# Two stacked fp32 cross-attention layers with text and image-prompt keys

A Trainium2 kernel in Tile, and a series of changes to it. Each change is traced through the code, then its result is given.

The kernel walks 16 turns (4 batches of 4 row tiles) in 80 groups of four heads, and each group has eight stops. The tensor engine forms layer 0's scores one group ahead; the vector, scalar and GpSimd engines turn them into the `es` tiles, and each `Unit` multiplies a head pair by values and context blocks in seven products. Layer 0's exponentials, layer 1, the output projections and the next batch's projections are queued as Python callables in `l1`, `pend`, `sub`, `late`, `proj` and `ew`, and each stop issues at most a few of them. Tiles come from pools with a fixed number of slots per tag, matmuls keep program order, and the framework derives all semaphores from the order in which the code touches each tile. A closing loop drains what is left after the last group.

## The inputs

The reference program's inputs, by name, type and shape:

~~~text
x: float32 [4, 512, 320]
ctx_2048: float32 [4, 1024, 512]
fside_S_0: float32 [512]
L0_xattn_W_q: float32 [320, 320]
L0_xattn_W_k: float32 [512, 320]
L0_xattn_W_v: float32 [512, 320]
L0_xattn_W_k_ip: float32 [512, 320]
L0_xattn_W_v_ip: float32 [512, 320]
L0_xattn_W_out: float32 [320, 320]
L0_xattn_b_out: float32 [320]
L1_xattn_Wq: float32 [320, 320]
L1_xattn_Wk: float32 [320, 512]
L1_xattn_Wv: float32 [320, 512]
L1_xattn_Wk_ip: float32 [320, 512]
L1_xattn_Wv_ip: float32 [320, 512]
L1_xattn_Wo: float32 [320, 320]
L1_xattn_bo: float32 [320]
~~~

## The kernel

This version passes the check below.

~~~python
from collections import deque
from contextlib import ExitStack
import numpy as np
import concourse.bacc as bacc
import concourse.bass as bass
import concourse.tile as tile
from concourse import mybir
from concourse._compat import with_exitstack
from concourse.bass_utils import run_bass_kernel_spmd
from concourse.masks import make_identity
F32 = mybir.dt.float32
AF = mybir.ActivationFunctionType
ALU = mybir.AluOpType
AX = mybir.AxisListType
PSUM = bass.MemoryType.PSUM
DRAM = bass.MemoryType.DRAM
P = 128
B, S, C = 4, 512, 320
T, E = 1024, 512
H, D = 20, 16
NIP = 4
NTXT0 = T - NIP
NTXT1 = 77
ST = S // P
TT = T // P
EC = E // P
CK = ((0, 128), (128, 128), (256, 64))
NC = len(CK)
HG = H // 4
TURNS = [(b, s) for b in range(B) for s in range(ST)]
R_TXT, R_IP, R_ALL, KR = 16, 17, 18, 19
NP = H // 2
NQ = ST * HG
QT = 256
V0W = D + NIP + 1
V1W = D + 1
V1P = H * V1W + 15
V1Q = 4 * V1W + 15
EH = E // 2
WIN = EH + V0W
TH = TT // 2
NEVER = -1e30
ZW = 32
ATTN_SCALE = 0.25
SEM_SCALE = 0.5
EPS2 = 1e-24
@with_exitstack
def xattn_pair(ctx_stack: ExitStack, tc: tile.TileContext, a: dict, out: bass.AP):
    nc = tc.nc
    def pool(name, bufs, **kw):
        return ctx_stack.enter_context(tc.tile_pool(name=name, bufs=bufs, **kw))
    cst = pool("cst", 1)
    big = pool("big", 1)
    wts = pool("wts", 2)
    ep = pool("ep", 8)
    e1p = pool("e1p", 6)
    st2 = pool("st2", 2)
    st3 = pool("st3", 3)
    dr = pool("dr", 3, space=DRAM)
    ps_sc = pool("ps_sc", 2, space=PSUM)
    ps_qs = pool("ps_qs", 1, space=PSUM)
    ps_tp = pool("ps_tp", 1, space=PSUM)
    def mm(out, lhsT, rhs, start, stop, on=False):
        tc.keep_in_program_order(nc.tensor.matmul(out, lhsT=lhsT, rhs=rhs, start=start, stop=stop, skip_group_check=on))
    def tr(out, in_, ident):
        tc.keep_in_program_order(nc.tensor.transpose(out, in_, ident))
    ending = [False]
    idle = [True]
    turn_of = [0]
    def tp(name):
        turn_of[0] += 1
        if idle[0] and turn_of[0] % 4:
            return ps_qs.tile([P, 512], F32, tag=f"qs{turn_of[0] % 4 - 1}", name=name)
        return ps_tp.tile([P, 512], F32, tag="tp", name=name)
    copies = [0]
    def evac(o, i):
        copies[0] += 1
        if copies[0] % 2:
            nc.vector.tensor_copy(o, i)
        else:
            nc.scalar.copy(o, i)
    ident = cst.tile([P, P], F32, name="ident")
    make_identity(nc, ident)
    kq = [[cst.tile([P, T], F32, name=f"kq{l}_{i}") for i in range(1 + l)] for l in range(2)]
    qq = [[cst.tile([P, P], F32, name=f"qq{l}_{i}") for i in range(1 + l)] for l in range(2)]
    nmz = [cst.tile([P, P], F32, name=f"nmz_{i}") for i in range(2)]
    zz = cst.tile([P, ZW], F32, name="zz")
    xv = {n: cst.tile([P, TH, V0W + EH + V0W], F32, name=f"xv_{n}") for n in ("11", "21", "t3", "t4")}
    xs = {n: cst.tile([P, TH, EH], F32, name=f"xs_{n}") for n in ("22", "t1", "t2")}
    own = cst.tile([H * NIP, H, D], F32, name="own")
    mask = cst.tile([P, TT + 1], F32, name="mask")
    last = cst.tile([P, 2], F32, name="last")
    drop = cst.tile([P, 1], F32, name="drop")
    wq = [cst.tile([P, NC, C], F32, name=f"wq{i}") for i in range(2)]
    wo0 = cst.tile([P, NC, C], F32, name="wo0")
    wo1 = cst.tile([P, NC, C], F32, name="wo1")
    bo = [cst.tile([P, C], F32, name=f"bo{i}") for i in range(2)]
    spat = cst.tile([P, ST], F32, name="spat")
    def load_chunks(t, name):
        for c, (c0, n) in enumerate(CK):
            nc.sync.dma_start(t[:n, c, :], a[name][c0 : c0 + n, :])
    def load_x(b, s, ns, pl, tag):
        t = pl.tile([P, ns, C], F32, tag=tag, name=f"{tag}_{b}_{s}")
        nc.sync.dma_start(t, a["x"][b, s * P : (s + ns) * P, :].rearrange("(t p) c -> p t c", p=P))
        return t
    recent = []
    def load_w(b, *names):
        for k, t in recent:
            if k == (b, names):
                return t
        t = wts.tile([P, EC, C + NIP], F32, tag="w", name=f"{'_'.join(names)}_{b}_{len(recent)}_{turn_of[0]}")
        for i, name in enumerate(names):
            src = a[name].rearrange("(n p) c -> p n c", p=P)
            if len(names) == 1:
                nc.sync.dma_start(t[:, :, 0:C], src)
            else:
                nc.sync.dma_start(t[:, :, i * 64 : i * 64 + 64], src[:, :, 2 * P : C])
        if names == ("L0_xattn_W_v",):
            nc.gpsimd.tensor_copy(t[:, :, C:], ipnT[:, :, b * NIP : (b + 1) * NIP])
        recent.append(((b, names), t))
        del recent[:-2]
        return t
    for w in (*wq, wo0, wo1):
        nc.vector.memset(w[64:, NC - 1, :], 0.0)
    load_chunks(wq[0], "L0_xattn_W_q")
    nc.scalar.dma_start(bo[0], a["L0_xattn_b_out"].partition_broadcast(P))
    nc.vector.memset(zz, 0.0)
    for i in range(2):
        nc.vector.memset(qq[1][i], 0.0)
        nc.vector.memset(nmz[i], 0.0)
    nc.gpsimd.memset(kq[1][0], 1.0)
    for r in range(4):
        rows = kq[1][0][32 * r : 32 * r + 32, :]
        for row, lo, hi in ((R_IP, 0, NTXT1), (R_TXT, NTXT1, T)):
            nc.gpsimd.affine_select(out=rows[:, lo:hi], in_=rows[:, lo:hi], compare_op=ALU.not_equal, fill=0.0,
                                    base=-row, pattern=[[0, hi - lo]], channel_multiplier=1)
    nc.vector.tensor_copy(kq[1][1], kq[1][0])
    nc.gpsimd.memset(last, 1.0)
    nc.gpsimd.memset(last[:, 1:2], -1.0)
    nc.gpsimd.affine_select(out=last, in_=last, compare_op=ALU.is_ge, fill=0.0, base=P - NIP - 1,
                            pattern=[[0, 2]], channel_multiplier=-1)
    nc.gpsimd.memset(drop, 0.0)
    nc.gpsimd.affine_select(out=drop, in_=drop, compare_op=ALU.is_ge, fill=NEVER, base=P - NIP - 1,
                            pattern=[[0, 1]], channel_multiplier=-1)
    for n in ("21", "t4"):
        nc.gpsimd.memset(xv[n], 0.0)
    nc.gpsimd.memset(xs["22"], 0.0)
    nc.gpsimd.memset(mask, 1.0)
    nc.gpsimd.affine_select(out=mask[:, 0:1], in_=mask[:, 0:1], compare_op=ALU.is_ge, fill=0.0, base=NTXT1 - 1,
                            pattern=[[0, 1]], channel_multiplier=-1)
    nc.gpsimd.affine_select(out=mask[:, 1:2], in_=mask[:, 1:2], compare_op=ALU.is_ge, fill=0.0, base=-NTXT1,
                            pattern=[[0, 1]], channel_multiplier=1)
    nc.gpsimd.memset(own, 1.0)
    nc.gpsimd.affine_select(out=own, in_=own, compare_op=ALU.is_ge, fill=0.0, base=0,
                            pattern=[[-NIP, H], [0, D]], channel_multiplier=1)
    nc.gpsimd.affine_select(out=own, in_=own, compare_op=ALU.is_ge, fill=0.0, base=NIP - 1,
                            pattern=[[NIP, H], [0, D]], channel_multiplier=-1)
    ipnT = cst.tile([P, EC, B * NIP], F32, name="ipnT")
    def normalised_ip():
        ipraw = st2.tile([B * NIP, E], F32, tag="pc", name="ipraw")
        for b in range(B):
            nc.scalar.dma_start(ipraw[b * NIP : (b + 1) * NIP, :], a["ctx_2048"][b, NTXT0:T, :])
        ipsq = st2.tile([B * NIP, E], F32, tag="pc", name="ipsq")
        ipn = cst.tile([B * NIP, 1], F32, name="ipn")
        nc.scalar.activation(ipsq, ipraw, AF.Square, accum_out=ipn)
        nc.vector.tensor_scalar(ipn, ipn, EPS2, None, ALU.max)
        ipl = cst.tile([B * NIP, 1], F32, name="ipl")
        nc.scalar.activation(ipl, ipn, AF.Sqrt)
        ipr = cst.tile([B * NIP, 1], F32, name="ipr")
        nc.vector.reciprocal(ipr, ipl)
        nc.vector.tensor_scalar(ipsq, ipraw, ipr, None, ALU.mult)
        pt = tp("pt_ipn")
        for e in range(EC):
            tr(pt[:, e * 16 : (e + 1) * 16], ipsq[:, e * P : (e + 1) * P], ident[:16, :16])
        nc.vector.tensor_copy(ipnT.rearrange("p e n -> p (e n)"), pt[:, 0 : EC * 16])
    class Batch:
        pass
    def zero_below(t):
        nc.gpsimd.memset(t[64:, NC - 1, :], 0.0)
        return t
    def transposed_x(src, ns, name, tag):
        n = ns * P
        t = zero_below(big.tile([P, NC, n], F32, tag=tag, name=name))
        def part(chunks):
            pt = tp(f"pt_{name}_{chunks[0]}")
            for k, c in enumerate(chunks):
                c0, m = CK[c]
                for j in range(ns):
                    tr(pt[:m, k * n + j * P : k * n + (j + 1) * P], src[:, j, c0 : c0 + m], ident)
            k = len([c for c in chunks if c < NC - 1])
            if k:
                evac(t[:, 0:k, :], pt[:, 0 : k * n].rearrange("p (c s) -> p c s", c=k))
            if NC - 1 in chunks:
                evac(t[:64, NC - 1, :], pt[:64, k * n : (k + 1) * n])
        return t, [lambda c=c: part(c) for c in (((0, 1), (2,)) if ns == 2 else ((0, 1, 2),))]
    def queries(t, ns, w, dst, name, tag):
        n = ns * P
        o = st2.tile([P, NC, n], F32, tag=tag, name=f"qs_{name}")
        def part(chunks):
            pt = tp(f"pt_{name}_{chunks[0]}")
            for k, c in enumerate(chunks):
                c0, m = CK[c]
                for i in range(NC):
                    mm(pt[:m, k * n : (k + 1) * n], w[:, i, c0 : c0 + m], t[:, i, :], i == 0, i == NC - 1)
            k = len([c for c in chunks if c < NC - 1])
            if k:
                nc.vector.tensor_scalar(o[:, 0:k, :], pt[:, 0 : k * n].rearrange("p (c s) -> p c s", c=k), ATTN_SCALE, None,
                                        ALU.mult)
            if NC - 1 in chunks:
                nc.vector.tensor_scalar(o[:64, NC - 1, :], pt[:64, k * n : (k + 1) * n], ATTN_SCALE, None, ALU.mult)
                nc.sync.dma_start(dst[0 : 2 * P, :].rearrange("(c p) s -> p c s", p=P), o[:, 0:2, :])
                nc.sync.dma_start(dst[2 * P : C, :], o[:64, NC - 1, :])
        return [lambda c=c: part(c) for c in (((0, 1), (2,)) if ns == 2 else ((0, 1, 2),))]
    def projections(b):
        z = Batch()
        z.kd = [dr.tile([C, T], F32, tag=f"k{l}", name=f"kd{l}_{b}") for l in range(2)]
        z.v0d = dr.tile([P, TT, H * V0W], F32, tag="v0", name=f"v0d_{b}")
        z.v1d = dr.tile([P, TT + 1, V1P], F32, tag="v1", name=f"v1d_{b}")
        z.q0d = dr.tile([C, S], F32, tag="q0", name=f"q0d_{b}")
        z.q1d = {}
        z.td = [dr.tile([P, TH, EH], F32, tag=f"t{i}", name=f"td{i}_{b}") for i in range(4)]
        z.xr = {}
        steps = []
        def quarter(n):
            tiles = (n, n + TH)
            box = {}
            def buffer(tag, shape):
                pl = big if b else ep if tag == "raw" else e1p
                return pl.tile(shape, F32, tag=tag if b else {"raw": "e0", "cT": "e1"}[tag], name=f"{tag}_{b}_{n}")
            def load():
                box["raw"] = buffer("raw", [P, 2, E])
                for i, t in enumerate(tiles):
                    nc.sync.dma_start(box["raw"][:, i, :], a["ctx_2048"][b, t * P : (t + 1) * P, :])
                box["cT"] = buffer("cT", [P, EC, QT])
            def turn(half):
                if half == 0:
                    load()
                pt = tp(f"pt_cT_{b}_{n}_{half}")
                for e in range(2):
                    ee = 2 * half + e
                    for i in range(2):
                        tr(pt[:, e * QT + i * P : e * QT + (i + 1) * P], box["raw"][:, i, ee * P : (ee + 1) * P], ident)
                evac(box["cT"][:, 2 * half : 2 * half + 2, :].rearrange("p e t -> p (e t)"), pt)
            def sums():
                x = [[box["raw"][:, i, k * EH : (k + 1) * EH] for k in range(2)] for i in range(2)]
                t = [st2.tile([P, 2, EH], F32, tag="vst", name=f"sums{k}_{b}_{n}") for k in range(2)]
                (t1, t2), (t3, t4) = [(u[:, 0, :], u[:, 1, :]) for u in t]
                one, minus = (last[:, 0:1], last[:, 1:2]) if n == TH - 1 else (1.0, -1.0)
                nc.vector.tensor_tensor(t1, x[0][1], x[0][0], ALU.subtract)
                nc.vector.scalar_tensor_tensor(t2, x[1][1], one, t1, ALU.mult, ALU.subtract)
                nc.vector.scalar_tensor_tensor(t3, x[1][1], minus, x[0][1], ALU.mult, ALU.add)
                nc.vector.scalar_tensor_tensor(t4, x[1][0], one, t2, ALU.mult, ALU.subtract)
                for i in range(4):
                    nc.sync.dma_start(z.td[i][:, n, :], t[i // 2][:, i % 2, :])
            def key_parts(l):
                if l == 0:
                    m = QT if n < TH - 1 else QT - NIP
                    return (("L0_xattn_W_k", 0, m),) + ((("L0_xattn_W_k_ip", m, QT),) if m < QT else ())
                m = 0 if n else NTXT1
                return ((("L1_xattn_Wk", 0, m),) if m > 0 else ()) + (("L1_xattn_Wk_ip", m, QT),)
            def keys(l):
                pt = tp(f"pt_k{l}_{b}_{n}")
                for name, lo, hi in key_parts(l):
                    w = load_w(b, name)
                    for i in range(2):
                        for e in range(EC):
                            mm(pt[:, i * QT + lo : i * QT + hi], w[:, e, i * P : (i + 1) * P], box["cT"][:, e, lo:hi],
                               e == 0, e == EC - 1)
                kst = st2.tile([P, 2, QT], F32, tag="kst", name=f"kst{l}_{b}_{n}")
                evac(kst.rearrange("p c t -> p (c t)"), pt)
                for i, t in enumerate(tiles):
                    nc.sync.dma_start(z.kd[l][0 : 2 * P, t * P : (t + 1) * P].rearrange("(c p) t -> p c t", p=P),
                                      kst[:, :, i * P : (i + 1) * P])
            def last_keys():
                pt = tp(f"pt_k_{b}_{n}")
                cuts = sorted({x for l in range(2) for part in key_parts(l) for x in part[1:]})
                for lo, hi in zip(cuts, cuts[1:]):
                    names = [next(w for w, x, y in key_parts(l) if x <= lo < y) for l in range(2)]
                    w = load_w(b, *names)
                    for e in range(EC):
                        mm(pt[:, lo:hi], w[:, e, 0:P], box["cT"][:, e, lo:hi], e == 0, e == EC - 1)
                kst = st2.tile([P, QT], F32, tag="kst", name=f"kst_{b}_{n}")
                evac(kst, pt[:, 0:QT])
                for l in range(2):
                    for i, t in enumerate(tiles):
                        nc.sync.dma_start(z.kd[l][2 * P : C, t * P : (t + 1) * P],
                                          kst[64 * l : 64 * l + 64, i * P : (i + 1) * P])
            def values0(i):
                t = tiles[i]
                w = load_w(b, "L0_xattn_W_v")
                pt = tp(f"pt_v0_{b}_{t}")
                for e in range(EC):
                    mm(pt[:, 0 : C + NIP], box["cT"][:, e, i * P : (i + 1) * P], w[:, e, :], e == 0, e == EC - 1)
                v = st2.tile([P, H, V0W], F32, tag="vst", name=f"v0_{b}_{t}")
                nc.gpsimd.memset(v[:, :, V0W - 1 : V0W], 1.0)
                nc.scalar.copy(v[:, :, 0:D], pt[:, 0:C].rearrange("p (h d) -> p h d", h=H))
                nc.vector.tensor_copy(v[:, :, D : D + NIP], pt[:, C : C + NIP].unsqueeze(1).to_broadcast([P, H, NIP]))
                nc.sync.dma_start(z.v0d[:, t, :], v.rearrange("p h w -> p (h w)"))
            def values1(t, src, w):
                pt = tp(f"pt_v1_{b}_{t}")
                for e in range(EC):
                    mm(pt[:, 0:C], src[:, e, :], w[:, e, 0:C], e == 0, e == EC - 1)
                v = st2.tile([P, V1P], F32, tag="vst", name=f"v1_{b}_{t}")
                heads = v[:, 0 : H * V1W].rearrange("p (h w) -> p h w", h=H)
                nc.gpsimd.memset(v[:, H * V1W : V1P], 0.0)
                nc.gpsimd.tensor_copy(heads[:, :, D], mask[:, t : t + 1].to_broadcast([P, H]))
                evac(heads[:, :, 0:D], pt[:, 0:C].rearrange("p (h d) -> p h d", h=H))
                nc.sync.dma_start(z.v1d[:, t, :], v)
            def values1_first(i):
                w = load_w(b, ("L1_xattn_Wv", "L1_xattn_Wv_ip")[i])
                m = big.tile([P, EC, P], F32, tag="raw", name=f"ctx_{b}_{i}")
                nc.gpsimd.memset(m, 0.0)
                lo, hi = ((0, NTXT1), (NTXT1, P))[i]
                nc.gpsimd.tensor_copy(m[:, :, lo:hi], box["cT"][:, :, lo:hi])
                values1(i, m, w)
            def values1_tile(i):
                t = tiles[i]
                values1(t + 1, box["cT"][:, :, i * P : (i + 1) * P], load_w(b, "L1_xattn_Wv_ip"))
            def values_ip():
                w = load_w(b, "L0_xattn_W_v_ip")
                z.vip = st2.tile([H * NIP, C], F32, tag="vip", name=f"vip_{b}")
                rep = big.tile([P, EC, H, NIP], F32, tag="xin", name=f"iprep_{b}")
                nc.gpsimd.tensor_copy(rep, box["cT"][:, :, QT - NIP : QT].unsqueeze(2).to_broadcast([P, EC, H, NIP]))
                pt = tp(f"pt_vip_{b}")
                for e in range(EC):
                    mm(pt[: H * NIP, 0:C], rep[:, e].rearrange("p h n -> p (h n)"), w[:, e, 0:C], e == 0, e == EC - 1)
                nc.vector.tensor_tensor(z.vip, pt[: H * NIP, 0:C], own.rearrange("p h d -> p (h d)"), ALU.mult)
            v1 = [lambda: values1_tile(0), lambda: values1_tile(1)]
            if n == 0:
                v1[0:1] = [lambda: values1_first(0), lambda: values1_first(1)]
            return [[lambda: turn(0), lambda: (turn(1), sums())], [lambda: keys(0)], [last_keys],
                    [lambda: values0(0), lambda: values0(1)], [values_ip] if n == 3 else [], [lambda: keys(1)], v1]
        def query_steps(s):
            hold = {}
            def first():
                t, hold["x"] = transposed_x(load_x(b, s, 2, big, "xin"), 2, f"xT0_{b}_{s}", "raw")
                hold["q"] = queries(t, 2, wq[0], z.q0d[:, s * P : (s + 2) * P], f"q0_{b}_{s}", "kst")
                hold["x"][0]()
            return [first, lambda: hold["x"][1](), lambda: hold["q"][0](), lambda: hold["q"][1]()]
        quarters = [quarter(n) for n in range(4)]
        q0 = query_steps(0) + query_steps(2)
        if b:
            return z, [f for kinds in quarters for kind in kinds for f in kind] + q0
        turns, keys0, last_k, v0, vip, keys1, v1 = [[f for kind in kinds for f in kind] for kinds in zip(*quarters)]
        return z, (turns, keys0 + last_k + q0, v0 + vip, keys1 + v1)
    G = [(turn, g) for turn in range(len(TURNS)) for g in range(HG)]
    stops = [0]
    late = deque()
    proj = deque()
    l1 = deque()
    sub = deque()
    ready = {}
    pend = []
    ew = deque()
    def load_quad(l, z, turn, g):
        s = TURNS[turn][1]
        q = z.q1d[turn] if l else z.q0d[:, s * P : (s + 1) * P]
        k = buffer(l, turn, g)
        for r in range(4):
            c = 64 * g + D * r
            nc.sync.dma_start(qq[l][k][32 * r : 32 * r + D, :], q[c : c + D, :])
            nc.sync.dma_start(kq[l][k][32 * r : 32 * r + D, :], z.kd[l][c : c + D, :])
    def buffer(l, turn, g):
        return (turn * HG + g) % 2 if l else 0
    def fill(c, m, name):
        ps = [ps_sc.tile([P, 2, 512], F32, tag="sc", name=f"sc{name}_{c}_{i}") for i in range(2)]
        for j in range(TH):
            t = (TH * c + j) * P
            for r in range(4):
                mm(ps[r // 2][:, r % 2, j * P : (j + 1) * P], kq[0][0][32 * r : 32 * r + D, t : t + P],
                   qq[0][0][32 * r : 32 * r + D, :], True, True)
        e = []
        for i in range(2):
            e.append(ep.tile([P, 2, TH, P], F32, tag="e0", name=f"e{name}_{c}_{i}"))
            nc.scalar.copy(e[i].rearrange("p h t s -> p (h t s)"), ps[i].rearrange("p h n -> p (h n)"))
            nc.vector.tensor_reduce(m[:, c, 2 * i : 2 * i + 2, :],
                                    ps[i][:, :, 0 : (TH - c) * P].rearrange("p h (t s) -> p h s t", s=P), AX.X, ALU.max)
        return e
    def later(n, steps):
        ew.extend((stops[0] + n, f) for f in steps)
    def layer1(turn):
        b, s = TURNS[turn]
        z = zs[b]
        e1, ms, qas, vq, box = {}, {}, {}, {}, {}
        def name_of(g):
            return f"1_{turn}_{g}"
        def do_max(g, i, half):
            if g not in ms:
                ms[g] = st2.tile([P, 2, 4], F32, tag="m1", name=f"m{name_of(g)}")
            k, m = buffer(1, turn, g), ms[g][:, :, 2 * i : 2 * i + 2]
            ps = ps_sc.tile([P, 2, 512], F32, tag="sc", name=f"mx{name_of(g)}_{i}_{half}")
            for j in range(2):
                r = 32 * (2 * i + j)
                mm(ps[:, j, :], qq[1][k][r : r + D, :], kq[1][k][r : r + D, half * 512 : half * 512 + 512], True, True)
            def rows(row):
                return nmz[k].rearrange("p (r n) -> p r n", r=4)[:, 2 * i : 2 * i + 2, row]
            if half == 0:
                nc.vector.tensor_reduce(rows(R_TXT), ps[:, :, 0:NTXT1], AX.X, ALU.max, negate=True)
            nc.vector.tensor_reduce(m[:, half, :], ps[:, :, 0 if half else NTXT1 : 512], AX.X, ALU.max, negate=True)
            if half:
                nc.vector.tensor_tensor(rows(R_IP), m[:, 0, :], m[:, 1, :], ALU.min)
        def do_sub(g):
            k = buffer(1, turn, g)
            pt = tp(f"pt_nm{name_of(g)}")
            tr(pt[:, 0:P], nmz[k], ident)
            qas[g] = st2.tile([P, P], F32, tag="qa", name=f"qa{name_of(g)}")
            nc.vector.tensor_tensor(qas[g], pt[:, 0:P], qq[1][k], ALU.add)
        def do_exp(g, i, half):
            k, name = buffer(1, turn, g), f"{name_of(g)}_{i}_{half}"
            ps = ps_sc.tile([P, 2, 512], F32, tag="sc", name=f"ex{name}")
            for j in range(TH):
                t = (TH * half + j) * P
                for h in range(2):
                    r = 32 * (2 * i + h)
                    mm(ps[:, h, j * P : (j + 1) * P], kq[1][k][r : r + KR, t : t + P], qas[g][r : r + KR, :], True, True)
            e = e1p.tile([P, 2, TH, P], F32, tag="e1", name=f"e{name}")
            nc.scalar.activation(e.rearrange("p i j s -> p (i j s)"), ps.rearrange("p i n -> p (i n)"), AF.Exp)
            e1[g, i, half] = e
        def do_pv(g):
            v, name = vq.pop(g), name_of(g)
            e = [[e1.pop((g, i, half)) for i in range(2)] for half in range(2)]
            pv = tp(f"pv{name}")
            for r in range(4):
                mm(pv[32 * r : 32 * r + 32, P : 2 * P], v[:, 0, r * V1W : r * V1W + 32], e[0][r // 2][:, r % 2, 0, :],
                   True, True)
            for t in range(TT):
                for r in range(4):
                    mm(pv[32 * r : 32 * r + 32, 0:P], v[:, t + 1, r * V1W : r * V1W + 32],
                       e[t // TH][r // 2][:, r % 2, t % TH, :], t == 0, t == TT - 1)
            pc = st2.tile([P, 2 * P], F32, tag="pc", name=f"pc{name}")
            nc.scalar.copy(pc, pv[:, 0 : 2 * P])
            late.append(lambda: normalise(g, pc))
        def normalise(g, pc):
            if "oT" not in box:
                box["oT"] = zero_below(big.tile([P, NC, P], F32, tag="oT1", name=f"oT1_{turn}"))
            oT, name = box["oT"], name_of(g)
            d = big.tile([P, 2 * P], F32, tag="den", name=f"den{name}")
            nc.vector.stream_shuffle(d, pc, [D] * 32)
            nc.vector.reciprocal(d, d)
            nc.gpsimd.tensor_tensor(d, pc, d, ALU.mult)
            o = big.tile([P, P], F32, tag="oq", name=f"oq{name}")
            nc.gpsimd.tensor_tensor(o, d[:, 0:P], d[:, P:], ALU.add)
            for r in range(4):
                lo = 64 * (g % 2) + D * r
                nc.sync.dma_start(oT[lo : lo + D, g // 2, :], o[32 * r : 32 * r + D, :])
            if g == HG - 1:
                late.extend([lambda: None] * 2 + [lambda: project(oT)])
        def project(oT):
            pt = tp(f"pt_y1_{turn}")
            for c in range(NC):
                mm(pt[:, 0:C], oT[:, c, :], wo1[:, c, :], c == 0, c == NC - 1)
            y = big.tile([P, C], F32, tag="y", name=f"y1_{turn}")
            nc.vector.tensor_tensor(y, pt[:, 0:C], z.xr[turn][:, 0, :], ALU.add)
            nc.sync.dma_start(out[b, s * P : (s + 1) * P, :], y)
        z.q1d[turn] = dr.tile([C, P], F32, tag="q1", name=f"q1d_{turn}")
        t, (x_part,) = transposed_x(z.xr[turn], 1, f"xT1_{turn}", "xT1")
        (q_part,) = queries(t, 1, wq[1], z.q1d[turn], f"q1_{turn}", "qst")
        def second():
            q_part()
            zx = z.xr[turn][:, 0, :]
            nc.gpsimd.tensor_tensor(zx, zx, bo[1], ALU.add)
        def values(g):
            if g < HG:
                vq[g] = st2.tile([P, TT + 1, V1Q], F32, tag="v1q", name=f"v1q_{turn}_{g}")
                nc.sync.dma_start(vq[g], z.v1d[:, :, g * 4 * V1W : g * 4 * V1W + V1Q])
        def load(g):
            load_quad(1, z, turn, g)
        def first_maxima(half):
            x = (turn * HG) % 2
            if half == 0:
                load(1)
                values(0)
            do_max(0, x, half)
            do_max(0, 1 - x, half)
            if half:
                sub.append(lambda: do_sub(0))
        def step(g, k):
            x, half = (k + turn * HG + g) % 2, k // 2
            def after(n):
                return (me, g + n) if g + n < HG else (ready[turn + 1], g + n - HG) if turn + 1 in ready else None
            nxt = after(1)
            if nxt and (g + 1 < HG or nxt[0].linked):
                nxt[0].do_max(nxt[1], 1 - x, half)
            if sub:
                sub.popleft()()
            do_exp(g, x, half)
            if k == 0 and pend:
                pend.pop()()
            if k == 1 and nxt and (g + 1 < HG or nxt[0].linked):
                nxt[0].values(nxt[1])
            if k == 3:
                pend.append(lambda: do_pv(g))
                if nxt and (g + 1 < HG or nxt[0].linked):
                    sub.append(lambda: nxt[0].do_sub(nxt[1]))
                two = after(2)
                if two and (g + 2 < HG or two[0].linked):
                    two[0].load(two[1])
        me = Turn()
        me.do_max, me.do_sub, me.values, me.load = do_max, do_sub, values, load
        def start():
            ready[turn] = me
            me.linked = len(l1) >= 4
            if len(l1) <= 4:
                load(0)
            if not me.linked:
                l1.extend(lambda half=half: first_maxima(half) for half in range(2))
            l1.extend(lambda g=g, k=k: step(g, k) for g in range(HG) for k in range(4))
        late.extend([x_part, second, start])
    class Turn:
        pass
    def l1_step():
        if l1:
            l1.popleft()()
        elif pend:
            pend.pop()()
    zs = {}
    es, ms, state = {}, {}, {}
    def of(turn):
        if turn not in state:
            state[turn] = {
                "pv": st2.tile([P, H, V0W], F32, tag="pv", name=f"pv0_{turn}"),
                "ss": st2.tile([P, H, 2], F32, tag="ss", name=f"ss0_{turn}"),
                "ips": st2.tile([P, H, NIP], F32, tag="ips", name=f"ips0_{turn}"),
            }
        return state[turn]
    def fill0(gi, c):
        if gi >= len(G):
            return
        name = f"0_{gi}"
        if c == 0:
            ms[gi] = big.tile([P, 2, 4, P], F32, tag="m0", name=f"m{name}")
        e = fill(c, ms[gi], name)
        for i in range(2):
            es[gi, i, c] = e[i]
        if c:
            m = ms[gi]
            nc.vector.tensor_tensor(m[:, 0], m[:, 0], m[:, 1], ALU.max)
            for i in range(2):
                x = m[:, 0, 2 * i : 2 * i + 2, :]
                nc.vector.scalar_tensor_tensor(x, x, drop[:, 0:1], e[i][:, :, TH - 1, :], ALU.add, ALU.max)
            if gi + 1 < len(G):
                turn, g = G[gi + 1]
                load_quad(0, zs[TURNS[turn][0]], turn, g)
    def max0(gi):
        if gi >= len(G):
            return
        turn, g = G[gi]
        name, m = f"0_{gi}", ms.pop(gi)
        pt = tp(f"mx{name}").rearrange("p (h t) -> p h t", h=4)
        for h in range(4):
            tr(pt[:, h, :], m[:, 0, h, :], ident)
        nc.vector.tensor_reduce(zz[:, 0:4], pt[:, :, 0 : P - NIP], AX.X, ALU.max, negate=True)
        nc.vector.tensor_copy(of(turn)["ips"][:, 4 * g : 4 * g + 4, :], pt[:, :, P - NIP :])
        zt = st2.tile([P, ZW], F32, tag="zt", name=f"zt{name}")
        nc.vector.transpose(zt, zz)
        zd = dr.tile([4, P], F32, tag="zd", name=f"zd{name}")
        for k in range(P // ZW):
            nc.sync.dma_start(zd[:, ZW * k : ZW * (k + 1)], zt[ZW * k : ZW * k + 4, :])
        bc = big.tile([P, 4, P], F32, tag="bc0", name=f"bc{name}")
        nc.sync.dma_start(bc, zd.partition_broadcast(P))
        def do_exp(i, c):
            e, mine = es[gi, i, c], bc[:, 2 * i : 2 * i + 2, :]
            if c == 0:
                nc.vector.tensor_tensor(e, e, mine.unsqueeze(2).to_broadcast([P, 2, TH, P]), ALU.add)
            else:
                nc.vector.scalar_tensor_tensor(e[:, :, TH - 1, :], e[:, :, TH - 1, :], drop[:, 0:1], mine, ALU.add, ALU.add)
                (nc.gpsimd if i else nc.vector).tensor_tensor(
                    e[:, :, 0 : TH - 1, :], e[:, :, 0 : TH - 1, :], mine.unsqueeze(2).to_broadcast([P, 2, TH - 1, P]), ALU.add)
            flat = e.rearrange("p h t s -> p (h t s)")
            nc.scalar.activation(flat, flat, AF.Exp)
            if c == 0:
                nc.gpsimd.tensor_tensor(e[:, 1], e[:, 1], e[:, 0], ALU.subtract)
        later(3, [lambda i=i, c=c: do_exp(i, c) for i in range(2) for c in range(2)])
    WINDOWS = {"11": (0, V0W + WIN), "21": (V0W, V0W + WIN), "t3": (0, WIN), "t4": (0, WIN)}
    def load_block(n, b):
        src = a["ctx_2048"][b].rearrange("(t p) e -> p t e", p=P)
        if n in ("t1", "t2", "t3", "t4"):
            t = xv[n][:, :, V0W : V0W + EH] if n in xv else xs[n]
            nc.sync.dma_start(t, zs[b].td[int(n[1]) - 1])
            return
        t = xv[n][:, :, V0W : V0W + EH] if n in xv else xs[n]
        i, k = int(n[0]) - 1, int(n[1]) - 1
        src = src[:, i * TH : (i + 1) * TH, k * EH : (k + 1) * EH]
        if i:
            nc.sync.dma_start(t[:, 0 : TH - 1, :], src[:, 0 : TH - 1, :])
            nc.sync.dma_start(t[: P - NIP, TH - 1, :], src[: P - NIP, TH - 1, :])
        else:
            nc.sync.dma_start(t, src)
    def window(gi, i, n):
        if gi < len(G):
            turn, g = G[gi]
            b, t0 = TURNS[turn][0], 0 if n in ("11", "t3") else TH
            for k in {"11": (0, 1), "21": (0,)}.get(n, (1,)):
                h, lo = 4 * g + 2 * i + k, 0 if k else V0W + EH
                nc.sync.dma_start(xv[n][:, :, lo : lo + V0W], zs[b].v0d[:, t0 : t0 + TH, h * V0W : (h + 1) * V0W])
    class Unit:
        def __init__(self, gi, i):
            self.gi, self.i, self.name = gi, i, f"{gi}_{i}"
            turn, g = G[gi]
            self.b, self.w, self.h = TURNS[turn][0], of(turn), 4 * g + 2 * i
            self.next = (gi + i, 1 - i)
            self.final = i == 1 and gi + 1 < len(G) and TURNS[G[gi + 1][0]][0] != self.b
            self.bank = [f"qs{(2 * gi + i + k) % 3}" for k in range(3)]
            self.v1, self.c1, self.v2, self.c2 = slice(0, V0W), slice(V0W, WIN), slice(EH, WIN), slice(0, EH)
        def e(self, block):
            return es[self.gi, self.i, int(block[1]) - 1][:, int(block[0]) - 1]
        def psum(self, k):
            return ps_qs.tile([P, 512], F32, tag=self.bank[k], name=f"b{k}_{self.name}")
        def product(self, out, block, n, start):
            l = self.s2 if block == "s2" else self.e(block)
            for t in range(TH):
                if n in xv:
                    lo, hi = WINDOWS[n]
                    o, r = out[:, 0 : hi - lo], xv[n][:, t, lo:hi]
                else:
                    o, r = out, xs[n][:, t, :]
                mm(o, l[:, t, :], r, start and t == 0, t == TH - 1, not start)
            if self.final:
                load_block(n, self.b + 1)
            if n in xv:
                window(*self.next, n)
        def sum2(self):
            self.s2 = st2.tile([P, TH, P], F32, tag="s2", name=f"s2_{self.name}")
            nc.gpsimd.tensor_tensor(self.s2, self.e("21"), self.e("22"), ALU.add)
        def square(self, x, r, k):
            junk = big.tile([P, EH], F32, tag="junk", name=f"junk{r}{k}_{self.name}")
            nc.scalar.activation(junk, x, AF.Square, accum_out=self.w["ss"][:, self.h + r, k : k + 1])
        def add_square(self, x, y, r, k):
            c = st2.tile([P, EH], F32, tag="c", name=f"c{r}{k}_{self.name}")
            nc.vector.tensor_tensor(c, x, y, ALU.add)
            self.square(c, r, k)
        def values(self, r):
            return self.w["pv"][:, self.h + r, :]
        def part0(self):
            self.b1, self.b2 = self.psum(0), self.psum(1)
            self.product(self.b1, "11", "11", True)
            p1 = big.tile([P, WIN], F32, tag="p1", name=f"p1_{self.name}")
            nc.scalar.copy(p1, self.b1[:, V0W : V0W + WIN])
            nc.gpsimd.tensor_tensor(self.e("11"), self.e("11"), self.s2, ALU.add)
            self.product(self.b2, "12", "21", True)
            nc.gpsimd.tensor_tensor(self.e("12"), self.e("12"), self.s2, ALU.subtract)
            self.add_square(self.b2[:, self.c2], p1[:, self.c2], 0, 0)
            nc.vector.tensor_tensor(self.values(0), self.b2[:, self.v2], p1[:, self.v2], ALU.add)
        def part1(self):
            self.b3 = self.psum(2)[:, 0:EH]
            self.product(self.b3, "11", "t1", True)
            self.p5 = big.tile([P, EH], F32, tag="p5", name=f"p5_{self.name}")
            nc.vector.tensor_copy(self.p5, self.b3)
            self.product(self.b1[:, self.c1], "s2", "t2", False)
            self.u = big.tile([P, EH], F32, tag="u", name=f"u_{self.name}")
            nc.scalar.copy(self.u, self.b1[:, self.c1])
        def part2(self):
            self.product(self.b3, "12", "22", False)
            self.add_square(self.b3, self.u, 0, 1)
            self.product(self.b1, "21", "t3", False)
            self.add_square(self.b1[:, self.c1], self.p5, 1, 1)
        def part3(self):
            self.product(self.b1, "22", "t4", False)
            self.square(self.b1[:, self.c1], 1, 0)
            nc.vector.tensor_copy(self.values(1), self.b1[:, self.v1])
    def finish(turn):
        b, s = TURNS[turn]
        w, z, name = state.pop(turn), zs[b], f"0_{turn}"
        def small(tag, shape):
            return (st2 if tag in ("pT", "oT") else big).tile(shape, F32, tag=tag, name=f"{tag}_{name}")
        def wide(t, n=NIP):
            return t.unsqueeze(2).to_broadcast([P, H, n])
        z.xr[turn] = xr = load_x(b, s, 1, st3, "xr")
        nc.gpsimd.tensor_tensor(xr, xr, bo[0].unsqueeze(1).to_broadcast([P, 1, C]), ALU.add)
        pv, ss, ips = w["pv"], w["ss"], w["ips"]
        r = small("r", [P, H])
        nc.vector.reciprocal(r, pv[:, :, V0W - 1])
        o = small("o", [P, H, D])
        nc.vector.tensor_tensor(o, pv[:, :, 0:D], wide(r, D), ALU.mult)
        sem = small("sem", [P, H, NIP])
        nc.vector.tensor_tensor(sem, pv[:, :, D : D + NIP], wide(r), ALU.mult)
        n2 = small("n2", [P, H])
        nc.vector.tensor_tensor(n2, ss[:, :, 0], ss[:, :, 1], ALU.add)
        nc.vector.tensor_tensor(n2, n2, r, ALU.mult)
        nc.vector.tensor_tensor(n2, n2, r, ALU.mult)
        nc.vector.tensor_scalar(n2, n2, EPS2, None, ALU.max)
        n1 = small("n1", [P, H])
        nc.scalar.activation(n1, n2, AF.Sqrt)
        rn = small("rn", [P, H])
        nc.vector.reciprocal(rn, n1)
        nc.vector.tensor_tensor(sem, sem, wide(rn), ALU.mult)
        pe = small("pe", [P, H, NIP])
        nc.vector.scalar_tensor_tensor(pe, sem, SEM_SCALE, ips, ALU.mult, ALU.add)
        mx = small("mx", [P, H])
        nc.vector.tensor_reduce(mx, pe, AX.X, ALU.max)
        nc.vector.tensor_tensor(pe, pe, wide(mx), ALU.subtract)
        nc.scalar.activation(pe, pe, AF.Exp)
        sums = small("sums", [P, H])
        nc.vector.tensor_reduce(sums, pe, AX.X, ALU.add)
        re = small("re", [P, H])
        nc.vector.reciprocal(re, sums)
        nc.vector.tensor_scalar(re, re, spat[:, s : s + 1], None, ALU.mult)
        nc.vector.tensor_tensor(pe, pe, wide(re), ALU.mult)
        of2, box = o.rearrange("p h d -> p (h d)"), {}
        def turn_ip():
            pt = tp(f"pt_p_{name}")
            tr(pt[: H * NIP, 0:P], pe.rearrange("p h n -> p (h n)"), ident)
            box["pT"] = small("pT", [H * NIP, P])
            nc.vector.tensor_copy(box["pT"], pt[: H * NIP, 0:P])
        def add_ip():
            pt = tp(f"pt_ip_{name}")
            mm(pt[:, 0:C], box["pT"], z.vip, True, True)
            nc.vector.tensor_tensor(of2, pt[:, 0:C], of2, ALU.add)
        def turn_out():
            pt = tp(f"pt_o_{name}")
            for c, (c0, n) in enumerate(CK):
                tr(pt[:n, c * P : (c + 1) * P], of2[:, c0 : c0 + n], ident)
            box["oT"] = zero_below(small("oT", [P, NC, P]))
            nc.vector.tensor_copy(box["oT"][:, 0:2].rearrange("p c s -> p (c s)"), pt[:, 0 : 2 * P])
            nc.vector.tensor_copy(box["oT"][:64, 2, :], pt[:64, 2 * P : 3 * P])
        def multiply():
            pt = tp(f"pt_y_{name}")
            for c in range(NC):
                mm(pt[:, 0:C], box["oT"][:, c, :], wo0[:, c, :], c == 0, c == NC - 1)
            nc.vector.tensor_tensor(xr[:, 0, :], pt[:, 0:C], xr[:, 0, :], ALU.add)
            layer1(turn)
        late.extend([lambda: None] * 2 + [turn_ip, add_ip, turn_out, multiply])
    z, (turns, scores, layer0, rest) = projections(0)
    zs[0] = z
    for f in turns:
        f()
    normalised_ip()
    for f in scores:
        f()
    load_quad(0, z, 0, 0)
    for f in layer0[:4]:
        f()
    load_chunks(wo0, "L0_xattn_W_out")
    load_chunks(wq[1], "L1_xattn_Wq")
    load_chunks(wo1, "L1_xattn_Wo")
    nc.sync.dma_start(bo[1], a["L1_xattn_bo"].partition_broadcast(P))
    nc.sync.dma_start(spat, a["fside_S_0"].rearrange("(t p) -> p t", p=P))
    fill0(0, 0)
    for f in layer0[4:6]:
        f()
    fill0(0, 1)
    for n in ("11", "21", "t1", "t2", "22", "t3", "t4"):
        load_block(n, 0)
    for f in layer0[6:]:
        f()
    max0(0)
    for n in xv:
        window(0, 0, n)
    proj.extend(rest)
    while ew:
        ew.popleft()[1]()
    idle[0] = False
    def end_stop():
        stops[0] += 1
        for _ in range(2):
            if ew and ew[0][0] <= stops[0]:
                ew.popleft()[1]()
    def item():
        for q in (sub, late, proj):
            if q:
                q.popleft()()
                break
    def stop(gi, k):
        item()
        if k == 3:
            max0(gi + 1)
        if k < 2:
            fill0(gi + 1, k)
        if k in (2, 4, 5, 6) or ending[0] and k < 2 or gi >= len(G) - HG and k == 7:
            l1_step()
        end_stop()
    units = {}
    def ahead(gi, i):
        if gi < len(G):
            units[gi, i] = Unit(gi, i)
            units[gi, i].sum2()
    ahead(0, 0)
    for gi, (turn, g) in enumerate(G):
        b, s = TURNS[turn]
        n = gi % NQ
        ending[0] = gi == len(G) - 1
        if n == 1 and b + 1 < B:
            zs[b + 1], steps = projections(b + 1)
            proj.extend(steps)
        if n == NQ - 2:
            while proj:
                proj.popleft()()
        for i in range(2):
            u = units.pop((gi, i))
            for k, part in enumerate((u.part0, u.part1, u.part2, u.part3)):
                part()
                stop(gi, 4 * i + k)
                if k == 2:
                    ahead(gi + i, 1 - i)
            for c in range(2):
                es.pop((gi, i, c))
        if g == HG - 1:
            finish(turn)
    idle[0] = True
    while sub or late or l1 or pend:
        item()
        l1_step()
_INS = [
    "x", "ctx_2048", "fside_S_0",
    "L0_xattn_W_q", "L0_xattn_W_k", "L0_xattn_W_v", "L0_xattn_W_k_ip", "L0_xattn_W_v_ip", "L0_xattn_W_out",
    "L0_xattn_b_out",
    "L1_xattn_Wq", "L1_xattn_Wk", "L1_xattn_Wv", "L1_xattn_Wk_ip", "L1_xattn_Wv_ip", "L1_xattn_Wo", "L1_xattn_bo",
]
def kernel(**inputs):
    nc = bacc.Bacc("TRN2", target_bir_lowering=False, num_devices=1)
    arrays, aps = {}, {}
    for name in _INS:
        v = np.asarray(inputs[name])
        if name.startswith("L1_xattn_W"):
            v = v.T
        v = np.ascontiguousarray(v)
        arrays[f"in_{name}_dram"] = v
        aps[name] = nc.dram_tensor(f"in_{name}_dram", v.shape, mybir.dt.from_np(v.dtype), kind="ExternalInput").ap()
    out = nc.dram_tensor("out_dram", (B, S, C), F32, kind="ExternalOutput").ap()
    with tile.TileContext(nc) as tc:
        xattn_pair(tc, aps, out)
    r = run_bass_kernel_spmd(nc, [arrays], core_ids=[0])
    return r.results[0]["out_dram"]
~~~

## The check

Each version is built for the chip and then run in the instruction-level simulator with its race detector on. The run must end, and the outputs must be finite and agree with the reference within bounds. A version can fail by a data race (a PSUM bank conflict among them), a semaphore race, a deadlock, NaN or inf, wrong values, a read of memory that it has not written, or a refusal by the build. The simulator fills memory that was never written with NaN and refuses most reads of bytes that still belong to an earlier tile. Tile gives a tile its slot at its first write; tiles of one tag take their slots in the order in which the code first writes them, while other ready work may be reordered; a deadlock over slots is found when the kernel is built.

## Change 1, to the kernel above

~~~diff
--- before.py
+++ after.py
@@ -564,13 +564,13 @@
                 nc.vector.tensor_tensor(e, e, mine.unsqueeze(2).to_broadcast([P, 2, TH, P]), ALU.add)
             else:
                 nc.vector.scalar_tensor_tensor(e[:, :, TH - 1, :], e[:, :, TH - 1, :], drop[:, 0:1], mine, ALU.add, ALU.add)
-                (nc.gpsimd if i else nc.vector).tensor_tensor(
-                    e[:, :, 0 : TH - 1, :], e[:, :, 0 : TH - 1, :], mine.unsqueeze(2).to_broadcast([P, 2, TH - 1, P]), ALU.add)
+                nc.gpsimd.tensor_tensor(e[:, :, 0 : TH - 1, :], e[:, :, 0 : TH - 1, :],
+                                        mine.unsqueeze(2).to_broadcast([P, 2, TH - 1, P]), ALU.add)
             flat = e.rearrange("p h t s -> p (h t s)")
             nc.scalar.activation(flat, flat, AF.Exp)
             if c == 0:
                 nc.gpsimd.tensor_tensor(e[:, 1], e[:, 1], e[:, 0], ALU.subtract)
-        later(3, [lambda i=i, c=c: do_exp(i, c) for i in range(2) for c in range(2)])
+        later(1, [lambda i=i, c=c: do_exp(i, c) for i in range(2) for c in range(2)])
     WINDOWS = {"11": (0, V0W + WIN), "21": (V0W, V0W + WIN), "t3": (0, WIN), "t4": (0, WIN)}
     def load_block(n, b):
         src = a["ctx_2048"][b].rearrange("(t p) e -> p t e", p=P)
@@ -766,7 +766,7 @@
             max0(gi + 1)
         if k < 2:
             fill0(gi + 1, k)
-        if k in (2, 4, 5, 6) or ending[0] and k < 2 or gi >= len(G) - HG and k == 7:
+        if k in ((0, 1, 2, 4, 5, 6) if ending[0] else (2, 4, 5, 6)):
             l1_step()
         end_stop()
     units = {}
~~~

The change moves the `bc` addition for the first three blocks of each head in the `c == 1` tile to `nc.gpsimd` for both head pairs, starts the queued exponentials two stops earlier, and drops the extra `l1_step` at `k == 7`. Two things are to be checked: whether `do_exp` has finished each `es` tile before `sum2` and `part0` read it, and whether the closing loop runs every step left in `l1` and `pend`.

`max0(gi + 1)` runs in `stop(gi, 3)` with `stops[0]` at 8·gi + 3, so `later(1, ...)` marks its entries for 8·gi + 4. `end_stop` reaches that count in the same stop and pops both `do_exp` calls for `i = 0`; stop 4 pops both for `i = 1`. Stops 0 and 1 filled the tiles, and `max0` emits the load of `bc`. `ahead(gi + 1, 0)` follows stop 6 and `ahead(gi + 1, 1)` stop 2 of the next group, so `sum2` and `part0` stand later in program order, from which the framework derives the waits.

`finish` for turn 15 follows the last stop, so all its layer 1 runs in the closing loop. Each `step(g, 3)` puts one `do_pv` in `pend`, and `step(g + 1, 0)` pops it. After the last `step(4, 3)` the queue `l1` is empty, so `l1_step` takes its `elif pend` branch. The loop's condition names `sub`, `late`, `l1` and `pend`, and entries that the dropped `k == 7` calls leave in `l1` run there.

Verdict: it passes the check.

Result: the version passed the check.

## Change 2, to the kernel above

~~~diff
--- before.py
+++ after.py
@@ -93,7 +93,7 @@
     drop = cst.tile([P, 1], F32, name="drop")
     wq = [cst.tile([P, NC, C], F32, name=f"wq{i}") for i in range(2)]
     wo0 = cst.tile([P, NC, C], F32, name="wo0")
-    wo1 = cst.tile([P, NC, C], F32, name="wo1")
+    wo1 = cst.tile([P, HG, C], F32, name="wo1")
     bo = [cst.tile([P, C], F32, name=f"bo{i}") for i in range(2)]
     spat = cst.tile([P, ST], F32, name="spat")
     def load_chunks(t, name):
@@ -120,11 +120,12 @@
         recent.append(((b, names), t))
         del recent[:-2]
         return t
-    for w in (*wq, wo0, wo1):
+    for w in (*wq, wo0):
         nc.vector.memset(w[64:, NC - 1, :], 0.0)
     load_chunks(wq[0], "L0_xattn_W_q")
     nc.scalar.dma_start(bo[0], a["L0_xattn_b_out"].partition_broadcast(P))
     nc.vector.memset(zz, 0.0)
+    nc.gpsimd.memset(wo1, 0.0)
     for i in range(2):
         nc.vector.memset(qq[1][i], 0.0)
         nc.vector.memset(nmz[i], 0.0)
@@ -349,6 +350,7 @@
     proj = deque()
     l1 = deque()
     sub = deque()
+    hold = [0]
     ready = {}
     pend = []
     ew = deque()
@@ -376,8 +378,6 @@
             nc.vector.tensor_reduce(m[:, c, 2 * i : 2 * i + 2, :],
                                     ps[i][:, :, 0 : (TH - c) * P].rearrange("p h (t s) -> p h s t", s=P), AX.X, ALU.max)
         return e
-    def later(n, steps):
-        ew.extend((stops[0] + n, f) for f in steps)
     def layer1(turn):
         b, s = TURNS[turn]
         z = zs[b]
@@ -431,24 +431,20 @@
             nc.scalar.copy(pc, pv[:, 0 : 2 * P])
             late.append(lambda: normalise(g, pc))
         def normalise(g, pc):
-            if "oT" not in box:
-                box["oT"] = zero_below(big.tile([P, NC, P], F32, tag="oT1", name=f"oT1_{turn}"))
-            oT, name = box["oT"], name_of(g)
+            if "o" not in box:
+                box["o"] = big.tile([P, HG, P], F32, tag="o1", name=f"o1_{turn}")
+            name = name_of(g)
             d = big.tile([P, 2 * P], F32, tag="den", name=f"den{name}")
             nc.vector.stream_shuffle(d, pc, [D] * 32)
             nc.vector.reciprocal(d, d)
             nc.gpsimd.tensor_tensor(d, pc, d, ALU.mult)
-            o = big.tile([P, P], F32, tag="oq", name=f"oq{name}")
-            nc.gpsimd.tensor_tensor(o, d[:, 0:P], d[:, P:], ALU.add)
-            for r in range(4):
-                lo = 64 * (g % 2) + D * r
-                nc.sync.dma_start(oT[lo : lo + D, g // 2, :], o[32 * r : 32 * r + D, :])
+            nc.gpsimd.tensor_tensor(box["o"][:, g, :], d[:, 0:P], d[:, P:], ALU.add)
             if g == HG - 1:
-                late.extend([lambda: None] * 2 + [lambda: project(oT)])
-        def project(oT):
+                late.extend([lambda: None, project])
+        def project():
             pt = tp(f"pt_y1_{turn}")
-            for c in range(NC):
-                mm(pt[:, 0:C], oT[:, c, :], wo1[:, c, :], c == 0, c == NC - 1)
+            for g in range(HG):
+                mm(pt[:, 0:C], box["o"][:, g, :], wo1[:, g, :], g == 0, g == HG - 1)
             y = big.tile([P, C], F32, tag="y", name=f"y1_{turn}")
             nc.vector.tensor_tensor(y, pt[:, 0:C], z.xr[turn][:, 0, :], ALU.add)
             nc.sync.dma_start(out[b, s * P : (s + 1) * P, :], y)
@@ -502,6 +498,7 @@
             me.linked = len(l1) >= 4
             if len(l1) <= 4:
                 load(0)
+                hold[0] = stops[0] + 1
             if not me.linked:
                 l1.extend(lambda half=half: first_maxima(half) for half in range(2))
             l1.extend(lambda g=g, k=k: step(g, k) for g in range(HG) for k in range(4))
@@ -509,6 +506,8 @@
     class Turn:
         pass
     def l1_step():
+        if stops[0] < hold[0]:
+            return
         if l1:
             l1.popleft()()
         elif pend:
@@ -570,7 +569,7 @@
             nc.scalar.activation(flat, flat, AF.Exp)
             if c == 0:
                 nc.gpsimd.tensor_tensor(e[:, 1], e[:, 1], e[:, 0], ALU.subtract)
-        later(3, [lambda i=i, c=c: do_exp(i, c) for i in range(2) for c in range(2)])
+        ew.extend(lambda i=i, c=c: do_exp(i, c) for i in range(2) for c in range(2))
     WINDOWS = {"11": (0, V0W + WIN), "21": (V0W, V0W + WIN), "t3": (0, WIN), "t4": (0, WIN)}
     def load_block(n, b):
         src = a["ctx_2048"][b].rearrange("(t p) e -> p t e", p=P)
@@ -732,7 +731,10 @@
         f()
     load_chunks(wo0, "L0_xattn_W_out")
     load_chunks(wq[1], "L1_xattn_Wq")
-    load_chunks(wo1, "L1_xattn_Wo")
+    for g in range(HG):
+        for r in range(4):
+            c = 64 * g + D * r
+            nc.sync.dma_start(wo1[32 * r : 32 * r + D, g, :], a["L1_xattn_Wo"][c : c + D, :])
     nc.sync.dma_start(bo[1], a["L1_xattn_bo"].partition_broadcast(P))
     nc.sync.dma_start(spat, a["fside_S_0"].rearrange("(t p) -> p t", p=P))
     fill0(0, 0)
@@ -748,13 +750,13 @@
         window(0, 0, n)
     proj.extend(rest)
     while ew:
-        ew.popleft()[1]()
+        ew.popleft()()
     idle[0] = False
-    def end_stop():
+    def end_stop(k):
         stops[0] += 1
-        for _ in range(2):
-            if ew and ew[0][0] <= stops[0]:
-                ew.popleft()[1]()
+        for _ in range({5: 2, 6: 1, 7: 1}.get(k, 0)):
+            if ew:
+                ew.popleft()()
     def item():
         for q in (sub, late, proj):
             if q:
@@ -762,13 +764,13 @@
                 break
     def stop(gi, k):
         item()
-        if k == 3:
-            max0(gi + 1)
         if k < 2:
             fill0(gi + 1, k)
         if k in (2, 4, 5, 6) or ending[0] and k < 2 or gi >= len(G) - HG and k == 7:
             l1_step()
-        end_stop()
+        if k == 2:
+            max0(gi + 1)
+        end_stop(k)
     units = {}
     def ahead(gi, i):
         if gi < len(G):
@@ -800,6 +802,7 @@
     while sub or late or l1 or pend:
         item()
         l1_step()
+        stops[0] += 1
 _INS = [
     "x", "ctx_2048", "fside_S_0",
     "L0_xattn_W_q", "L0_xattn_W_k", "L0_xattn_W_v", "L0_xattn_W_k_ip", "L0_xattn_W_v_ip", "L0_xattn_W_out",
~~~

The change keeps layer 1's head outputs in `box["o"]` against a re-laid, zero-padded `wo1`, moves `max0` to `k == 2`, fixes the stops that drain `ew`, and adds `hold`. Two things are to be checked: whether the rows of `box["o"]` that hold no head output are finite and meet zero rows of `wo1`, and whether `do_exp` is issued for both tiles `sum2` reads before `ahead` runs.

`do_pv` takes 32 columns of `v` per head, `r * V1W : r * V1W + 32`, and `V1W` is 17. In each 32-row block of `pc`, rows 0 to 15 are the head, row 16 its denominator, and rows 17 to 31 come from the next head's columns or the pad that `values1` zeroes. Row 16 sums exponentials taken after their maximum was subtracted, so every row divided by it is finite. `wo1` is zeroed whole, and its 20 loads fill only rows `32 * r : 32 * r + D`; the other rows contribute zero.

`max0(gi + 1)` queues four calls in stop 2, after `fill0` in stops 0 and 1. `end_stop` pops two in stop 5 and one each in stops 6 and 7. `ahead(gi + 1, 0)`, after stop 6, reads the `i = 0` tiles served in stop 5; `ahead(gi + 1, 1)` follows stop 2 of the next group. `hold` skips `l1_step` only in the stop or closing iteration that ran `start`, because `stops[0]` rises every stop and closing iteration.

Verdict: it passes the check.

Result: the version passed the check.

## Change 3, to the kernel above

~~~diff
--- before.py
+++ after.py
@@ -570,7 +570,7 @@
             nc.scalar.activation(flat, flat, AF.Exp)
             if c == 0:
                 nc.gpsimd.tensor_tensor(e[:, 1], e[:, 1], e[:, 0], ALU.subtract)
-        later(3, [lambda i=i, c=c: do_exp(i, c) for i in range(2) for c in range(2)])
+        later(1, [lambda i=i, c=c: do_exp(i, c) for i in range(2) for c in range(2)])
     WINDOWS = {"11": (0, V0W + WIN), "21": (V0W, V0W + WIN), "t3": (0, WIN), "t4": (0, WIN)}
     def load_block(n, b):
         src = a["ctx_2048"][b].rearrange("(t p) e -> p t e", p=P)
@@ -756,7 +756,7 @@
             if ew and ew[0][0] <= stops[0]:
                 ew.popleft()[1]()
     def item():
-        for q in (sub, late, proj):
+        for q in (late, proj):
             if q:
                 q.popleft()()
                 break
~~~

The change starts the queued exponentials two stops earlier and stops `item` from draining `sub`, leaving that to `step`. Two things are to be checked: whether `do_sub` has created `qas[g]` before `do_exp` of layer 1 reads it, and whether layer 0's `do_exp` calls, issued earlier, still follow the writes of `bc` and `es` that they use.

`sub` is filled in two places: `first_maxima(1)` appends `do_sub(0)`, and `step(g, 3)` appends the next group's `do_sub` when that group is in the same turn or in a `linked` one. Either way the next entry of `l1` is a `step`: `first_maxima(1)` stands directly before `step(0, 0)`, and a linked turn's 20 steps directly follow the earlier turn's. `step` runs `sub.popleft()()` before `do_exp(g, x, half)`, so `qas[g]` is written first. The `do_max` ahead of that pop writes `nmz` of the other buffer.

`max0(gi + 1)` runs in `stop(gi, 3)` with `stops[0]` at 8·gi + 3. Its entries fall due at 8·gi + 4, which `end_stop` of that stop reaches: two calls there, two in stop 4. `fill0(gi + 1, 1)`, in stop 1, has already read the raw last block into `ms`, and `max0` has emitted the load of `bc`. The one `bc0` slot is next written in `stop(gi + 1, 3)`, behind all four readers, and `sum2` comes after stop 6.

Verdict: it passes the check.

Result: the version passed the check.

## Change 4, on top of change 1

~~~diff
--- before.py
+++ after.py
@@ -797,9 +797,10 @@
         if g == HG - 1:
             finish(turn)
     idle[0] = True
-    while sub or late or l1 or pend:
+    while sub or late or l1:
+        if l1:
+            l1.popleft()()
         item()
-        l1_step()
 _INS = [
     "x", "ctx_2048", "fside_S_0",
     "L0_xattn_W_q", "L0_xattn_W_k", "L0_xattn_W_v", "L0_xattn_W_k_ip", "L0_xattn_W_v_ip", "L0_xattn_W_out",
~~~

The change rewrites the closing loop so that it pops `l1` directly before calling `item`, and takes `pend` out of the loop's condition. Two things are to be checked: whether `do_sub` writes `qas[g]` before `do_exp` reads it now that `l1` goes ahead of `item`, and whether every `do_pv` placed in `pend` is called before the loop ends.

`step(g, 3)` appends the next `do_sub` to `sub`, and `item` in the same iteration takes `sub` before `late` and `proj`. The entry from `first_maxima(1)` is served the same way before `step(0, 0)`. `step` also pops `sub` ahead of its own `do_exp`. So `qas[g]` is written before its reader.

`pend` receives one `do_pv` in each `step(g, 3)`. Two places take from it: `step` with `k == 0`, and `l1_step` when `l1` is empty. The closing loop no longer calls `l1_step`. `finish` for turn 15 follows the last stop, so all 20 steps of that turn run in this loop. Its `step(0, 0)` takes turn 14's last `do_pv`, and later steps take those of groups 0 to 3. `step(4, 3)` appends `do_pv(4)`; no step follows, and the loop ends with that entry still in `pend`.

Thus `normalise` never runs with `g == HG - 1` for turn 15 and `project(oT)` is never queued. The 128 rows of `out` for `b = 3`, `s = 3` stay unwritten, which the simulator holds as NaN.

Verdict: it produces NaN or inf.

Result: the version produced NaN or inf.

~~~text
output 0 (4, 512, 320): relative error nan (under 2e-2 is asked for); farthest at (3, 384, 0): nan for -1.068453073501587; 40960 of 655360 elements are not finite
~~~
